# First version of a separable long convolution: on-chip filter network, Toeplitz products in split float32r, and a hand-synchronised four-engine pipeline

A Trainium2 kernel in raw Bass, reviewed for correctness before it was run.

## The reference

~~~python
import numpy as np
import jax
import jax.numpy as jnp
def _softmax(x, axis=-1):
    return jax.nn.softmax(x, axis=axis)
def _gelu(x):
    return jax.nn.gelu(x, approximate=True)
def _silu(x):
    return jax.nn.silu(x)
def _sigmoid(x):
    return jax.nn.sigmoid(x)
def _layernorm(x, axis=-1, eps=1e-5):
    m = jnp.mean(x, axis=axis, keepdims=True)
    v = jnp.var(x, axis=axis, keepdims=True)
    return (x - m) / jnp.sqrt(v + eps)
def _scatter_add(tgt, idx, src, axis=0):
    return tgt.at[idx].add(src)
def _segment_sum(src, seg, n):
    return jax.ops.segment_sum(src, seg, n)
kernel_name = 'mk_conv_seq_d1_conv_nhwc256_f4589f'
def setup_inputs(seed: int = 0):
    np.random.seed(seed)
    _w = jnp.asarray
    def _rec_inputs():
        import jax
        import jax.numpy as jnp
        _gk = jax.random.key(seed)
        x = -0.0003929 + 0.9999 * jax.random.normal(jax.random.fold_in(_gk, 1), (4, 64, 256, 256), jnp.float32)
        return x
    x = _rec_inputs()
    def _L0_conv_setup():
        import jax, jax.numpy as jnp
        import numpy as np
        import math
        B, D_MODEL, EMB, ORDER, SEQ = (4, 64, 33, 64, 256)
        TARGET, FAST_PCT, SLOW_PCT = (0.01, 0.3, 1.5)
        def _pos_emb(L, emb_dim):
            t = jnp.linspace(0.0, 1.0, L)[None, :, None]
            bands = (emb_dim - 1) // 2
            t_r = jnp.linspace(0.0, L - 1.0, L)[None, :, None]
            w = 2.0 * math.pi * t_r / L
            f = jnp.linspace(0.0001, bands - 1.0, bands)[None, None]
            zc = jnp.exp(-1j * f * w)
            z = jnp.concatenate([t, zc.real, zc.imag], axis=-1)
            return (z.astype(jnp.float32), t.astype(jnp.float32))
        def _implicit_filter(z, w1, b1, w2, b2, w3, b3, wo, freq, t, deltas):
            h = jnp.sin(freq * (z @ w1 + b1))
            h = jnp.sin(freq * (h @ w2 + b2))
            h = jnp.sin(freq * (h @ w3 + b3))
            h = h @ wo
            decay = jnp.exp(-t * jnp.abs(deltas))
            return h * decay
        key = jax.random.key(seed)
        ks = jax.random.split(key, 24)
        z, _ = _pos_emb(SEQ, EMB)
        def lin(k, fan_in, fan_out):
            return jax.random.normal(k, (fan_in, fan_out), jnp.float32) / np.sqrt(fan_in)
        inp = {'x': jax.random.normal(ks[0], (B, D_MODEL, SEQ, SEQ), jnp.float32), 'z': z, 'Xw1': lin(ks[1], EMB, ORDER), 'Xb1': jax.random.normal(ks[2], (ORDER,), jnp.float32) * 0.02, 'Xw2': lin(ks[3], ORDER, ORDER), 'Xb2': jax.random.normal(ks[4], (ORDER,), jnp.float32) * 0.02, 'Xw3': lin(ks[5], ORDER, ORDER), 'Xb3': jax.random.normal(ks[6], (ORDER,), jnp.float32) * 0.02, 'Xwo': lin(ks[7], ORDER, D_MODEL), 'Xfreq': jnp.ones((1, ORDER), jnp.float32), 'Yw1': lin(ks[8], EMB, ORDER), 'Yb1': jax.random.normal(ks[9], (ORDER,), jnp.float32) * 0.02, 'Yw2': lin(ks[10], ORDER, ORDER), 'Yb2': jax.random.normal(ks[11], (ORDER,), jnp.float32) * 0.02, 'Yw3': lin(ks[12], ORDER, ORDER), 'Yb3': jax.random.normal(ks[13], (ORDER,), jnp.float32) * 0.02, 'Ywo': lin(ks[14], ORDER, D_MODEL), 'Yfreq': jnp.ones((1, ORDER), jnp.float32), 'bias': jax.random.normal(ks[15], (D_MODEL,), jnp.float32), 'L': SEQ}
        return inp
    _L0_conv_all = _L0_conv_setup()
    _L0_conv_in = {k: v for k, v in _L0_conv_all.items() if k in ('z', 'Xw1', 'Xb1', 'Xw2', 'Xb2', 'Xw3', 'Xb3', 'Xwo', 'Xfreq', 'Yw1', 'Yb1', 'Yw2', 'Yb2', 'Yw3', 'Yb3', 'Ywo', 'Yfreq', 'bias', )}
    del _L0_conv_all
    return {
        "x": x,
        "L0_conv_z": _L0_conv_in["z"],
        "L0_conv_Xw1": _L0_conv_in["Xw1"],
        "L0_conv_Xb1": _L0_conv_in["Xb1"],
        "L0_conv_Xw2": _L0_conv_in["Xw2"],
        "L0_conv_Xb2": _L0_conv_in["Xb2"],
        "L0_conv_Xw3": _L0_conv_in["Xw3"],
        "L0_conv_Xb3": _L0_conv_in["Xb3"],
        "L0_conv_Xwo": _L0_conv_in["Xwo"],
        "L0_conv_Xfreq": _L0_conv_in["Xfreq"],
        "L0_conv_Yw1": _L0_conv_in["Yw1"],
        "L0_conv_Yb1": _L0_conv_in["Yb1"],
        "L0_conv_Yw2": _L0_conv_in["Yw2"],
        "L0_conv_Yb2": _L0_conv_in["Yb2"],
        "L0_conv_Yw3": _L0_conv_in["Yw3"],
        "L0_conv_Yb3": _L0_conv_in["Yb3"],
        "L0_conv_Ywo": _L0_conv_in["Ywo"],
        "L0_conv_Yfreq": _L0_conv_in["Yfreq"],
        "L0_conv_bias": _L0_conv_in["bias"],
    }
def reference(x, L0_conv_z, L0_conv_Xw1, L0_conv_Xb1, L0_conv_Xw2, L0_conv_Xb2, L0_conv_Xw3, L0_conv_Xb3, L0_conv_Xwo, L0_conv_Xfreq, L0_conv_Yw1, L0_conv_Yb1, L0_conv_Yw2, L0_conv_Yb2, L0_conv_Yw3, L0_conv_Yb3, L0_conv_Ywo, L0_conv_Yfreq, L0_conv_bias):
    import jax
    import jax.numpy as jnp
    def _L0_conv_ref(x, z, Xw1, Xb1, Xw2, Xb2, Xw3, Xb3, Xwo, Xfreq, Yw1, Yb1, Yw2, Yb2, Yw3, Yb3, Ywo, Yfreq, bias, L):
        import jax, jax.numpy as jnp
        import numpy as np
        import math
        B, D_MODEL, EMB, ORDER, SEQ = (4, 64, 33, 64, 256)
        TARGET, FAST_PCT, SLOW_PCT = (0.01, 0.3, 1.5)
        def _pos_emb(L, emb_dim):
            t = jnp.linspace(0.0, 1.0, L)[None, :, None]
            bands = (emb_dim - 1) // 2
            t_r = jnp.linspace(0.0, L - 1.0, L)[None, :, None]
            w = 2.0 * math.pi * t_r / L
            f = jnp.linspace(0.0001, bands - 1.0, bands)[None, None]
            zc = jnp.exp(-1j * f * w)
            z = jnp.concatenate([t, zc.real, zc.imag], axis=-1)
            return (z.astype(jnp.float32), t.astype(jnp.float32))
        def _implicit_filter(z, w1, b1, w2, b2, w3, b3, wo, freq, t, deltas):
            h = jnp.sin(freq * (z @ w1 + b1))
            h = jnp.sin(freq * (h @ w2 + b2))
            h = jnp.sin(freq * (h @ w3 + b3))
            h = h @ wo
            decay = jnp.exp(-t * jnp.abs(deltas))
            return h * decay
        d_model = x.shape[1]
        t = jnp.linspace(0.0, 1.0, L)[None, :, None].astype(jnp.float32)
        max_dec = math.log(TARGET) / FAST_PCT
        min_dec = math.log(TARGET) / SLOW_PCT
        deltas = jnp.linspace(min_dec, max_dec, d_model)[None, None].astype(jnp.float32)
        hx = _implicit_filter(z, Xw1, Xb1, Xw2, Xb2, Xw3, Xb3, Xwo, Xfreq, t, deltas)
        hy = _implicit_filter(z, Yw1, Yb1, Yw2, Yb2, Yw3, Yb3, Ywo, Yfreq, t, deltas)
        k = jnp.einsum('ijk,imk->ijmk', hx, hy)[0]
        k = jnp.transpose(k, (2, 0, 1))
        fft_size = 2 * L
        k_f = jnp.fft.rfft2(k, s=(fft_size, fft_size)) / fft_size
        u_f = jnp.fft.rfft2(x.astype(jnp.float32), s=(fft_size, fft_size))
        y = jnp.fft.irfft2(u_f * k_f, s=(fft_size, fft_size))[..., :L, :L]
        out = y + x * bias[:, None, None]
        return out.astype(x.dtype)
    def _gn(v, G=32, eps=1e-5):
        B_, H_, W_, C_ = v.shape
        g = v.reshape(B_, H_, W_, G, C_ // G)
        m = jnp.mean(g, axis=(1, 2, 4), keepdims=True)
        s = jnp.var(g, axis=(1, 2, 4), keepdims=True)
        return ((g - m) / jnp.sqrt(s + eps)).reshape(v.shape)
    def _ln_c(v, eps=1e-6):
        m = jnp.mean(v, axis=-1, keepdims=True)
        s = jnp.var(v, axis=-1, keepdims=True)
        return (v - m) / jnp.sqrt(s + eps)
    def _ln_t(v, eps=1e-5):
        m = jnp.mean(v, axis=-1, keepdims=True)
        s = jnp.var(v, axis=-1, keepdims=True)
        return (v - m) / jnp.sqrt(s + eps)
    def _to_tokens(v):
        B_, H_, W_, C_ = v.shape
        return v.reshape(B_, H_ * W_, C_)
    def _from_tokens(t, like):
        return t.reshape(like.shape)
    x = _L0_conv_ref(x, L0_conv_z, L0_conv_Xw1, L0_conv_Xb1, L0_conv_Xw2, L0_conv_Xb2, L0_conv_Xw3, L0_conv_Xb3, L0_conv_Xwo, L0_conv_Xfreq, L0_conv_Yw1, L0_conv_Yb1, L0_conv_Yw2, L0_conv_Yb2, L0_conv_Yw3, L0_conv_Yb3, L0_conv_Ywo, L0_conv_Yfreq, L0_conv_bias, 256)
    return x
_drawn_inputs = setup_inputs
def setup_inputs(seed=0):
    import zlib
    import numpy as np
    out = dict(_drawn_inputs(seed))
    spreads = {'L0_conv_Xfreq': (1.0, 0.6), 'L0_conv_Yfreq': (1.0, 0.6)}
    factors = {'L0_conv_z': 7.879,
     'L0_conv_Xw1': 7.804,
     'L0_conv_Xb1': 8.0,
     'L0_conv_Xw2': 7.846,
     'L0_conv_Xb2': 8.0,
     'L0_conv_Xw3': 7.545,
     'L0_conv_Xb3': 8.0,
     'L0_conv_Xwo': 7.489,
     'L0_conv_Yw1': 7.49,
     'L0_conv_Yb1': 8.0,
     'L0_conv_Yw2': 6.866,
     'L0_conv_Yb2': 8.0,
     'L0_conv_Yw3': 7.297,
     'L0_conv_Yb3': 8.0,
     'L0_conv_Ywo': 7.44}
    for name, (base, spread) in spreads.items():
        noise = np.random.default_rng([zlib.crc32(name.encode()), seed]).standard_normal(out[name].shape)
        drawn = base * np.exp(spread * noise) if base else spread * noise
        out[name] = jnp.asarray(drawn.astype(out[name].dtype))
    for name, factor in factors.items():
        out[name] = (out[name] * factor).astype(out[name].dtype)
    return out
~~~

## The kernel

A first version; none has passed the check yet.

The kernel evaluates both implicit-filter networks on chip, stores the reversed, zero-padded filter rows to DRAM, and loads them back as Toeplitz tiles through overlapping access patterns. Each 256×256 image is then convolved with two matrix products. The upper half of the contraction runs as three float32r products of high and low parts, and the lower half, which reaches only 128 output columns, runs in plain float32. Sync, PE, ACT and DVE are software-pipelined over rings of four PSUM banks, with eight images per loop trip and stage 1 running two images ahead of stage 2. DVE adds the bias term while it drains the second product.

~~~python
import math
from contextlib import ExitStack
import numpy as np
import concourse.bass as bass
from concourse import mybir
F32 = mybir.dt.float32
F32R = mybir.dt.float32r
ALU = mybir.AluOpType
ACT = mybir.ActivationFunctionType
P = 128
H = P
TWO_PI = 2.0 * math.pi
PI_A = 6.28125
PI_B = 0.0019350051879882812
PI_C = TWO_PI - PI_A - PI_B
ROUND = 1.5 * 2.0 ** 23
PI_INSIDE = 3.1415925
LAYERS = 3
RING = 4
BODY = 8
LEAD = 2
def decay_table(seq, channels, fft_size):
    t = np.linspace(0.0, 1.0, seq).astype(np.float32)
    deltas = np.linspace(math.log(0.01) / 1.5, math.log(0.01) / 0.3, channels).astype(np.float32)
    decay = np.exp(-(t[None, :] * np.abs(deltas)[:, None])).astype(np.float32)
    return np.concatenate([decay, decay / np.float32(fft_size)], axis=0)
def backwards(ap):
    step, count = ap.ap[-1]
    return bass.AP(ap.tensor, ap.offset + step * (count - 1), [*ap.ap[:-1], [-step, count]])
def build_program(nc, x, z_t, first_w, mid_w, out_w, columns, bias, decay, out):
    B, C, S, _ = x.shape
    E = z_t.shape[0]
    N = B * C
    ORDER = mid_w[0][0].shape[0]
    assert S == 2 * H and 2 * C == P and 2 * ORDER == P and B == RING and BODY == 2 * B
    ITERS = N // BODY
    PAIRS = BODY // 2
    GROW = S + P
    grev = nc.dram_tensor("filters_reversed", (P, GROW), F32, kind="Internal").ap()
    with ExitStack() as ctx:
        def sb(name, shape, dt=F32):
            return ctx.enter_context(nc.sbuf_tensor(name, shape, dt))
        def sem(name):
            return ctx.enter_context(nc.semaphore(name))
        zt = sb("zt", [P, S])
        w_first = sb("w_first", [P, ORDER])
        w_mid = sb("w_mid", [P, LAYERS - 1, ORDER])
        w_out = sb("w_out", [P, C])
        cols = sb("cols", [P, LAYERS + 1])
        decay_sb = sb("decay_sb", [P, S])
        bias_bc = sb("bias_bc", [P, C])
        angle = sb("angle", [P, S])
        turns = sb("turns", [P, S])
        whole = sb("whole", [P, S])
        red = sb("red", [P, 3, S])
        hidden = sb("hidden", [P, S])
        grow = sb("grow", [P, GROW])
        x_raw = sb("x_raw", [P, BODY, 2, S])
        x_hi = sb("x_hi", [P, RING, S], F32R)
        x_lo = sb("x_lo", [P, RING, S], F32R)
        z_hi = sb("z_hi", [P, RING, S], F32R)
        z_lo = sb("z_lo", [P, RING, S], F32R)
        z_raw = sb("z_raw", [P, RING, S])
        y_out = sb("y_out", [P, BODY, 2, S])
        t_stage = sb("t_stage", [P, 2, 2, S])
        t_hi = sb("t_hi", [P, 2, 2, S], F32R)
        t_lo = sb("t_lo", [P, 2, 2, S], F32R)
        t_raw = sb("t_raw", [P, 2, 2, H])
        psz = ctx.enter_context(nc.psum_tensor("psz", [P, RING, 2, S], F32))
        psy = ctx.enter_context(nc.psum_tensor("psy", [P, RING, 2, S], F32))
        params_landed = sem("params_landed")
        mlp_product = sem("mlp_product")
        mlp_step = sem("mlp_step")
        mlp_reduced = sem("mlp_reduced")
        mlp_sine = sem("mlp_sine")
        rows_ready = sem("rows_ready")
        rows_stored = sem("rows_stored")
        x_landed = [sem(f"x_landed{q}") for q in range(PAIRS)]
        t_landed = [sem(f"t_landed{q}") for q in range(2)]
        y_stored = [sem(f"y_stored{q}") for q in range(PAIRS)]
        t_hi_done = sem("t_hi_done")
        t_split = sem("t_split")
        x_hi_done = sem("x_hi_done")
        x_split = sem("x_split")
        z_product = sem("z_product")
        z_hi_done = sem("z_hi_done")
        z_lo_done = sem("z_lo_done")
        z_raw_done = sem("z_raw_done")
        y_product = sem("y_product")
        y_done = sem("y_done")
        halves = [slice(0, ORDER), slice(ORDER, P)]
        param_loads = [(bias_bc[:, :], bias.partition_broadcast(P)), (decay_sb[:, :], decay)]
        for f, rows in enumerate(halves):
            param_loads.append((zt[rows.start:rows.start + E, :], z_t))
            param_loads.append((w_first[rows.start:rows.start + E, :], first_w[f]))
            param_loads += [(w_mid[rows, l, :], mid_w[f][l]) for l in range(LAYERS - 1)]
            param_loads.append((w_out[rows, :], out_w[f]))
            param_loads += [(cols[rows, l:l + 1], columns[f][l]) for l in range(LAYERS + 1)]
        block = ctx.enter_context(nc.Block())
        @block.sync
        def _(sp):
            def load_x(channel, slot):
                for s in (slot, slot + 1):
                    src = x[s % B, bass.ds(channel, 1), :, :].rearrange("o (k p) j -> p (o k) j", p=P)
                    sp.dma_start(x_raw[:, s, :, :], src).then_inc(x_landed[slot // 2], 16)
            def store_y(channel, slot):
                for s in (slot, slot + 1):
                    dst = out[s % B, bass.ds(channel, 1), :, :].rearrange("o (k p) j -> p (o k) j", p=P)
                    sp.dma_start(dst, y_out[:, s, :, :]).then_inc(y_stored[slot // 2], 16)
            def load_t(channel, parity):
                src = bass.AP(grev.tensor, channel * GROW, [[1, P], [C * GROW, 2], [1, S]])
                sp.dma_start(t_stage[:, parity, :, :], src).then_inc(t_landed[parity], 16)
            for dst, src in param_loads:
                sp.dma_start(dst, src).then_inc(params_landed, 16)
            for slot in range(0, BODY, 2):
                load_x(slot // B, slot)
            sp.wait_ge(rows_ready, 2)
            sp.dma_start(grev, grow[:, :]).then_inc(rows_stored, 16)
            sp.wait_ge(rows_stored, 16)
            load_t(0, 0)
            load_t(1, 1)
            def iteration(i, last):
                if not last:
                    sp.wait_ge(t_split, 2 * i + 1)
                    load_t(2 * i + 2, 0)
                for m in range(1, BODY, 2):
                    sp.wait_ge(y_done, BODY * i + m + 1)
                    store_y(2 * i + m // B, m - 1)
                    if not last:
                        load_x(2 * i + 2 + m // B, m - 1)
                    if m == 1 and not last:
                        sp.wait_ge(t_split, 2 * i + 2)
                        load_t(2 * i + 3, 1)
            with sp.Fori(0, ITERS - 1) as i:
                iteration(i, False)
            iteration(ITERS - 1, True)
            for q in range(PAIRS):
                sp.wait_ge(y_stored[q], 32 * ITERS)
        @block.tensor
        def _(pe):
            pe.wait_ge(params_landed, 16 * len(param_loads))
            for l in range(LAYERS + 1):
                if l:
                    pe.wait_ge(mlp_sine, l)
                for rows in halves:
                    k = slice(rows.start, rows.start + E) if l == 0 else rows
                    w = w_first[k, :] if l == 0 else w_mid[k, l - 1, :] if l < LAYERS else w_out[k, :]
                    src = zt[k, :] if l == 0 else hidden[k, :]
                    mm = pe.matmul(psz[rows, l, 0, :], w, src, start=True, stop=True)
                mm.then_inc(mlp_product, 1)
            def product(ps, hi, lo, raw, parity, f):
                pe.matmul(ps, hi, t_hi[:, parity, f, :], start=True, stop=False)
                pe.matmul(ps, hi, t_lo[:, parity, f, :], start=False, stop=False)
                pe.matmul(ps, lo, t_hi[:, parity, f, :], start=False, stop=False)
                return pe.matmul(ps[:, 0:H], raw, t_raw[:, parity, f, :], start=False, stop=True)
            def stage1(i, m):
                s, parity = m % BODY, m // B % 2
                if m % 2 == 0:
                    pe.wait_ge(x_split, PAIRS * i + m // 2 + 1)
                if m % B == 0:
                    pe.wait_ge(t_split, 2 * i + m // B + 1)
                for jc in range(2):
                    j = slice(jc * P, jc * P + P)
                    mm = product(psz[:, s % RING, jc, :], x_hi[:, s % RING, j], x_lo[:, s % RING, j],
                                 x_raw[:, s, 1, j], parity, 0)
                mm.then_inc(z_product, 1)
            def stage2(i, m):
                s, parity = m % RING, m // B % 2
                pe.wait_ge(z_raw_done, BODY * i + m + 1)
                pe.wait_ge(z_lo_done, BODY * i + m + 1)
                for ic in range(2):
                    r = slice(ic * P, ic * P + P)
                    mm = product(psy[:, s, ic, :], z_hi[:, s, r], z_lo[:, s, r], z_raw[:, s, r], parity, 1)
                mm.then_inc(y_product, 1)
            for m in range(LEAD):
                stage1(0, m)
            def iteration(i, last):
                for m in range(BODY):
                    if not last or m + LEAD < BODY:
                        stage1(i, m + LEAD)
                    stage2(i, m)
            with pe.Fori(0, ITERS - 1) as i:
                iteration(i, False)
            iteration(ITERS - 1, True)
        @block.scalar
        def _(act):
            for l in range(LAYERS):
                act.wait_ge(mlp_reduced, l + 1)
                nc.scalar.activation(hidden[:, :], red[:, 2, :], ACT.Sin).then_inc(mlp_sine, 1)
            def split_t(channel, parity, landed):
                act.wait_ge(t_landed[parity], landed)
                nc.scalar.copy(t_raw[:, parity, :, :], t_stage[:, parity, :, H:S])
                nc.scalar.copy(t_hi[:, parity, :, :], t_stage[:, parity, :, :]).then_inc(t_hi_done, 1)
            def split_x(slot, landed):
                act.wait_ge(x_landed[slot // 2], landed)
                r = slot % RING
                nc.scalar.copy(x_hi[:, r:r + 2, :], x_raw[:, slot:slot + 2, 0, :]).then_inc(x_hi_done, 1)
            def evacuate(i, m):
                s = m % RING
                act.wait_ge(z_product, BODY * i + m + 1)
                nc.scalar.copy(z_hi[:, s, :], backwards(psz[:, s, 0, :])).then_inc(z_hi_done, 1)
                nc.scalar.copy(z_raw[:, s, :], backwards(psz[:, s, 1, :])).then_inc(z_raw_done, 1)
            split_x(0, 32)
            split_x(2, 32)
            split_t(0, 0, 16)
            for m in range(LEAD):
                evacuate(0, m)
            def iteration(i, last):
                for m in range(BODY):
                    if not last or m + LEAD < BODY:
                        evacuate(i, m + LEAD)
                    if m % 2 == 0 and not (last and m + RING >= BODY):
                        split_x((m + RING) % BODY, 32 * (i + 1 + (m + RING) // BODY))
                    if m == 0:
                        split_t(2 * i + 1, 1, 16 * (i + 1))
                    if m == B and not last:
                        split_t(2 * i + 2, 0, 16 * (i + 2))
            with act.Fori(0, ITERS - 1) as i:
                iteration(i, False)
            iteration(ITERS - 1, True)
        @block.vector
        def _(dve):
            steps = [0]
            def step(ins):
                steps[0] += 1
                ins.then_inc(mlp_step, 1)
                dve.wait_ge(mlp_step, steps[0])
            nc.vector.memset(grow[:, S:GROW], 0.0).then_inc(rows_ready, 1)
            dve.wait_ge(params_landed, 16 * len(param_loads))
            for l in range(LAYERS):
                dve.wait_ge(mlp_product, l + 1)
                step(nc.vector.tensor_scalar(angle[:, :], psz[:, l, 0, :], cols[:, l:l + 1],
                                             cols[:, LAYERS:LAYERS + 1], ALU.add, ALU.mult))
                step(nc.vector.tensor_scalar(turns[:, :], angle[:, :], 1.0 / TWO_PI, ROUND, ALU.mult, ALU.add))
                step(nc.vector.tensor_scalar(whole[:, :], turns[:, :], ROUND, None, ALU.subtract))
                step(nc.vector.scalar_tensor_tensor(out=red[:, 0, :], in0=whole[:, :], scalar=-PI_A,
                                                    in1=angle[:, :], op0=ALU.mult, op1=ALU.add))
                step(nc.vector.scalar_tensor_tensor(out=red[:, 1, :], in0=whole[:, :], scalar=-PI_B,
                                                    in1=red[:, 0, :], op0=ALU.mult, op1=ALU.add))
                step(nc.vector.scalar_tensor_tensor(out=red[:, 0, :], in0=whole[:, :], scalar=-PI_C,
                                                    in1=red[:, 1, :], op0=ALU.mult, op1=ALU.add))
                nc.vector.tensor_scalar(red[:, 2, :], red[:, 0, :], PI_INSIDE, -PI_INSIDE,
                                        ALU.min, ALU.max).then_inc(mlp_reduced, 1)
            dve.wait_ge(mlp_product, LAYERS + 1)
            nc.vector.tensor_tensor(backwards(grow[:, 0:S]), psz[:, LAYERS, 0, :], decay_sb[:, :],
                                    ALU.mult).then_inc(rows_ready, 1)
            def split_t(channel, parity):
                dve.wait_ge(t_hi_done, channel + 1)
                nc.vector.tensor_tensor(t_lo[:, parity, :, :], t_stage[:, parity, :, :],
                                        t_hi[:, parity, :, :].bitcast(F32), ALU.subtract).then_inc(t_split, 1)
            def split_x(pair, slot):
                dve.wait_ge(x_hi_done, pair + 1)
                r = slot % RING
                nc.vector.tensor_tensor(x_lo[:, r:r + 2, :], x_raw[:, slot:slot + 2, 0, :],
                                        x_hi[:, r:r + 2, :].bitcast(F32), ALU.subtract).then_inc(x_split, 1)
            def split_z(i, m):
                s = m % RING
                dve.wait_ge(z_hi_done, BODY * i + m + 1)
                nc.vector.tensor_tensor(z_lo[:, s, :], backwards(psz[:, s, 0, :]), z_hi[:, s, :].bitcast(F32),
                                        ALU.subtract).then_inc(z_lo_done, 1)
            def finish_y(i, m):
                dve.wait_ge(y_product, BODY * i + m + 1)
                if m % 2 == 0:
                    dve.wait_ge(y_stored[m // 2], 32 * i)
                nc.vector.scalar_tensor_tensor(out=y_out[:, m, :, :], in0=x_raw[:, m, :, :],
                                               scalar=bias_bc[:, bass.ds(2 * i + m // B, 1)],
                                               in1=backwards(psy[:, m % RING, :, :]),
                                               op0=ALU.mult, op1=ALU.add).then_inc(y_done, 1)
            split_x(0, 0)
            split_x(1, 2)
            split_t(0, 0)
            for m in range(LEAD):
                split_z(0, m)
            def iteration(i, last):
                for m in range(BODY):
                    if not last or m + LEAD < BODY:
                        split_z(i, m + LEAD)
                    if m % 2 == 0 and not (last and m + RING >= BODY):
                        split_x(PAIRS * i + (m + RING) // 2, (m + RING) % BODY)
                    if m == 0:
                        split_t(2 * i + 1, 1)
                    if m == B and not last:
                        split_t(2 * i + 2, 0)
                    finish_y(i, m)
            with dve.Fori(0, ITERS - 1) as i:
                iteration(i, False)
            iteration(ITERS - 1, True)
def kernel(**inputs):
    import concourse.bacc as _bacc
    from concourse.bass_utils import run_bass_kernel_spmd as _run
    nc = _bacc.Bacc("TRN2", target_bir_lowering=False, num_devices=1)
    arrays = {}
    def given(name, a):
        a = np.ascontiguousarray(a)
        arrays[name] = a
        return nc.dram_tensor(name, a.shape, mybir.dt.from_np(a.dtype), kind="ExternalInput").ap()
    x = np.asarray(inputs["x"])
    _, channels, seq, _ = x.shape
    def weight(f, name):
        return given(f"{f}{name}", inputs[f"L0_conv_{f}{name}"])
    def column(f, name):
        return given(f"{f}{name}", np.asarray(inputs[f"L0_conv_{f}{name}"]).reshape(-1, 1))
    args = [
        given("x_dram", x),
        given("z_t", np.asarray(inputs["L0_conv_z"])[0].T),
        [weight(f, "w1") for f in "XY"],
        [[weight(f, "w2"), weight(f, "w3")] for f in "XY"],
        [weight(f, "wo") for f in "XY"],
        [[column(f, n) for n in ("b1", "b2", "b3", "freq")] for f in "XY"],
        given("bias_dram", inputs["L0_conv_bias"]),
        given("decay", decay_table(seq, channels, 2 * seq)),
    ]
    out = nc.dram_tensor("out_dram", x.shape, mybir.dt.from_np(x.dtype), kind="ExternalOutput").ap()
    build_program(nc, *args, out)
    r = _run(nc, [arrays], core_ids=[0])
    return r.results[0]["out_dram"]
~~~

## The check

The check is the build for the chip, then a run in the instruction-level simulator with its race detector on. The run must end, and the outputs must be finite and agree with the reference within bounds. The ways it can end:

A. it passes
B. a data race: two accesses to the same memory (SBUF, PSUM or DRAM) that nothing orders, a PSUM bank conflict among them
C. a semaphore race: a wait that different increments can meet, or an increment or clear that is not ordered with a wait and can change what the wait sees
D. deadlock or hang: instructions wait on each other for ever, whether the build finds the cycle, the simulator stops, or the run times out
E. NaN or inf turns up in an output or on the way
F. wrong values: finite, but they differ from the reference by more than the check allows
G. a read of memory that was never written or still holds another tile's data, or an access out of bounds
H. the build refuses the kernel: no space, an operand or instruction that the hardware rules do not allow, or a check of the builder such as low-precision accumulation
I. the chip stops the program with an error

## The review, before the run

**Index algebra: safe.**
- `grow` holds h reversed followed by 128 zeros. `load_t` therefore gives T[p,s] = h[255-p-s], with largest index 127+255 = 382 < 384.
- Lower rows need T[p,s+128] for s < 128, which is `t_raw` into `ps[:, 0:H]`.
- `backwards` restores order for z and y. The 1/512 sits in the Y half of `decay_table`.

**Filter network: safe.**
- Every dependent DVE step waits on `mlp_step`. `hidden` and `red[:, 2, :]` are rewritten only after the chain `mlp_reduced`, `mlp_sine`, `mlp_product`.
- The four layers use four different banks, and the two matmuls of a layer write different quadrants.
- `PI_A` has few bits, so the reduction is exact enough. The clamp stays inside π.
- `zt` and `w_first` are read only on their 33 loaded rows per half.

**DMA counts: safe.**
- There are 20 parameter loads, and PE and DVE each wait for 320.
- Each `x_landed[q]` gains 32 per round; ACT waits 32(i+1) or 32(i+2), matching the slot.
- `t_landed` has one load in flight per parity. `y_stored` is waited at 32·i, and finally at 1024.
- `load_x` follows `y_done` for both slots of the pair, after every reader of `x_raw`.

**Ring reuse: safe.**
- stage1(m+4) follows stage2(m) on PE, and stage2(m) has waited on `z_raw_done` and `z_lo_done` for m. The psz bank is therefore drained.
- stage2(m+4) waits for split_z(m+4), which DVE issues after finish_y(m). This protects psy.
- ACT rewrites `x_hi`, `z_hi` and `t_hi` only after an `evacuate` whose `z_product` count puts the old PE readers in the past. For example, `split_t(2*i+1, 1, ...)` follows evacuate(i,2), hence stage2(i-1,7).
- The last trip drops the same work on all engines, and no cycle of waits appears.

**Accumulation: safe on the numbers.** The jc=1 group's `start=True` clears bits over the whole bank, but the jc=0 group is already finished and its data stay.

**Least trusted: the psz evacuation.** `psz` is `[P, RING, 2, S]` in F32, so one ring slot is 2·256·4 = 2048 bytes, exactly one bank. `psz[:, s, 0, :]` and `psz[:, s, 1, :]` are two halves of the same bank on the same partitions.

ACT does this:
`nc.scalar.copy(z_hi[:, s, :], backwards(psz[:, s, 0, :])).then_inc(z_hi_done, 1)`
and then at once `nc.scalar.copy(z_raw[:, s, :], backwards(psz[:, s, 1, :])).then_inc(z_raw_done, 1)`.

DVE's `split_z` waits only for `z_hi_done` and reads `psz[:, s, 0, :]`. For image 0, count 1 on `z_hi_done` releases DVE exactly when ACT begins reading the other half of bank 0. Nothing orders the two. `z_raw_done` is waited on only by PE.

The ACT copy of 256 elements takes a few hundred nanoseconds, so the overlap is the normal case, possible for all 256 images. The Trainium skill's PSUM page says that two engines on one bank and quadrant collide even when both only read, and even on disjoint columns; the chip then raises an error and the readers get wrong data. Making DVE wait on `z_raw_done`, or placing the two halves in different banks, would close this.

The remaining doubt is whether the race detector counts a read against a read as a bank conflict. If it counts only pairs with a write, no other unordered pair was found.

**Smaller doubts.** These are negative steps in hand-built access patterns, float32 and float32r matmuls in one group, the final `stop=True` covering only columns 0–127, and error amplification through three sine layers with weights scaled about 7.5 times.

Chances: A 0.27, B 0.56, C 0.02, D 0.02, E 0.01, F 0.04, G 0.02, H 0.04, I 0.02.

Forecast: B

## The result

The version failed with a data race.

~~~text
PsumBankConflict: PSUM bank conflict (core 0): DVE READ(psz) and the earlier Activation READ(psz) both use PSUM bank 0, partitions 0-31, and nothing orders them: the earlier instruction is Activation instruction #9 and engine DVE is only synchronized with Activation instructions through #8. Two engines may not access one 2048-byte PSUM bank within the same 32-partition quadrant at the same time, reads included and whether or not their bytes overlap (here partitions 0-127 on Activation and 0-127 on DVE): the bank is one single-ported RAM per partition and the hardware does not arbitrate. On trn2 the NEFF runs to completion and NRT reports TRAINIUM_NC_ERROR_TYPE_PSUM_COLLISION (NRT_EXEC_COMPLETED_WITH_ERR, code 1004), a colliding read can return corrupted data and a colliding Activation or DVE write is mostly dropped; measured for every pairing of a PE write, an Activation read or write and a DVE read or write in one block, clean across quadrants and across banks. Order the two with a semaphore wait, or put them on different banks. (neuron-cc's scheduler fences such pairs, in a pass concourse does not run; Tile serializes the accesses to each PSUM bank.)
Prior Instruction I-594 : ACT TensorCopy out=[dt.float32@z_raw_set:[[1024, 128], [1, 256]]] in=[dt.float32@psz_set+511:[[2048, 128], [-1, 256]]]  update:S[z_raw_done]++1
Current Instruction I-753 : DVE TensorTensor wait:S[z_hi_done]>=1 out=[dt.float32r@z_lo_set:[[1024, 128], [1, 256]]] in=[dt.float32@psz_set+255:[[2048, 128], [-1, 256]], dt.float32@z_hi_set:[[1024, 128], [1, 256]]] op=AluOpType.subtract  update:S[z_lo_done]++1
~~~

## The repair

A later version passed the same check. Against the failing version:

~~~diff
--- before.py
+++ after.py
@@ -85,7 +85,6 @@
         z_product = sem("z_product")
         z_hi_done = sem("z_hi_done")
         z_lo_done = sem("z_lo_done")
-        z_raw_done = sem("z_raw_done")
         y_product = sem("y_product")
         y_done = sem("y_done")
         halves = [slice(0, ORDER), slice(ORDER, P)]
@@ -166,7 +165,6 @@
                 mm.then_inc(z_product, 1)
             def stage2(i, m):
                 s, parity = m % RING, m // B % 2
-                pe.wait_ge(z_raw_done, BODY * i + m + 1)
                 pe.wait_ge(z_lo_done, BODY * i + m + 1)
                 for ic in range(2):
                     r = slice(ic * P, ic * P + P)
@@ -198,8 +196,8 @@
             def evacuate(i, m):
                 s = m % RING
                 act.wait_ge(z_product, BODY * i + m + 1)
+                nc.scalar.copy(z_raw[:, s, :], backwards(psz[:, s, 1, :]))
                 nc.scalar.copy(z_hi[:, s, :], backwards(psz[:, s, 0, :])).then_inc(z_hi_done, 1)
-                nc.scalar.copy(z_raw[:, s, :], backwards(psz[:, s, 1, :])).then_inc(z_raw_done, 1)
             split_x(0, 32)
             split_x(2, 32)
             split_t(0, 0, 16)
~~~

## Which parts matter

Each of these was run through the same check:

- only the part of the repair at lines 169 to 169 (from `pe.wait_ge(z_raw_done, BODY * i + m + 1)`) of the failing version: failed with a data race, as before
- only the part of the repair at lines 201 to 202 (from `nc.scalar.copy(z_hi[:, s, :], backwards(psz[:, s, 0, :])).then_inc(z_h`) of the failing version: deadlocked ("DeadlockException: Deadlock detected! / simulate(): machine quiescent with 7 timeline(s) still parked — deadlock: /   core 0 I-277: parked on SemWait { wait: SyncWait { sync_type: semaphore, id: 124, ant_name: Some("z_raw_done"), wait_mode: sem_ge_reg, wait_value: None, wait_reg: Some("PE_tmp_274") }, receive_overhead_ns: 12 }")
- the repair without its part at lines 88 to 88 (from `z_raw_done = sem("z_raw_done")`) of the failing version: passed the check

## Why

**Layout.** `psz` is declared `[P, RING, 2, S]` in F32. One ring slot therefore takes 2 × 256 × 4 = 2048 bytes, which is one PSUM bank. The halves `psz[:, s, 0, :]` and `psz[:, s, 1, :]` share that bank on all 128 partitions.

**The fault.** In `evacuate`, ACT copies half 0 to `z_hi` and increments `z_hi_done`. It then copies half 1 to `z_raw` and increments `z_raw_done`. In `split_z`, DVE runs `dve.wait_ge(z_hi_done, BODY * i + m + 1)` and reads half 0 again. The first copy thus releases DVE while ACT still has its second read of the same bank to do. Only PE waits on `z_raw_done`, so nothing orders DVE against that second copy.

**The message, counted out.** The instructions that ACT issues before the conflict are:
- #1 to #3: three `ACT.Sin` activations.
- #4 and #5: the copies of `split_x(0, 32)` and `split_x(2, 32)`.
- #6 and #7: the two copies of `split_t(0, 0, 16)`.
- #8 and #9: the `z_hi` and `z_raw` copies of `evacuate(0, 0)`.

This matches "only synchronized with Activation instructions through #8" and the earlier instruction being #9. The address `psz_set+511` with step -1 is half 1 of slot 0 read backwards (256 + 255). The address `psz_set+255` is half 0. The DVE wait `S[z_hi_done]>=1` is that of `split_z(0, 0)` in the prologue. No byte is shared; the conflict is over the bank.

**What removes it.** The cure is the new order inside `evacuate`. The `z_raw` copy goes first without an increment, and the `z_hi` copy goes last with `z_hi_done`. DVE's existing wait now covers both ACT reads of the bank. This orders the accesses rather than hiding them.

Removing `pe.wait_ge(z_raw_done, BODY * i + m + 1)` cures nothing by itself. That part alone failed with a data race as before. It has to accompany the new order because the reordered code no longer increments `z_raw_done`.

With only the reorder, PE's `stage2(0, 0)` comes after the `LEAD` prologue calls of `stage1` and `stage1(0, 2)`, and it waits for `z_raw_done` to reach 1. No instruction increments that semaphore any more. The deadlock report shows a wait on `z_raw_done`, with its value in a PE register.

PE still receives a complete `z_raw` without that wait. `z_lo_done` follows `z_hi_done`, and `z_hi_done` now follows the `z_raw` copy on ACT. The same chain protects the bank from `stage1` four images later.

The declaration `z_raw_done = sem("z_raw_done")` has no effect: the repair without its removal passed.

**Not settled.** Making DVE wait on `z_raw_done`, or giving the halves separate banks, is not run. What the later release of DVE costs in time is not shown either.

## On a chip

Yes, if the two reads overlap in time, which the failing code allows for every image. The Trainium skill's page "PSUM — Partial Sum Buffer" reports a ScalarE read against a VectorE read on one bank and quadrant, disjoint columns included, as raising `PSUM_COLLISION` (status 1004), with colliding readers mostly getting wrong data. This kernel itself was not run on a chip.

## The review in hindsight

The review was right in letter and in place. The deciding step was to compute the slot size, "2·256·4 = 2048 bytes, exactly one bank", and then ask which ACT instruction `z_hi_done` actually covers. It stated that count 1 releases DVE "exactly when ACT begins reading the other half of bank 0", and the tool named the same two instructions.

Its main open question was whether the detector counts a read against a read. The message answers it: "reads included and whether or not their bytes overlap".

Its two suggested cures differ from the repair, which reorders the ACT copies, and neither was run. The smaller doubts it listed, such as negative steps and mixed float32r and float32 groups, remain in the repaired code, which passed.

## What to carry to other kernels

When a PSUM tile is split into parts, compute bytes per part and see which parts share a 2048-byte bank. Semaphores must then order different engines by bank and quadrant, reads against reads included, not by address. If one engine reads a bank several times before handing it to another, put the handover increment on its last access. When a semaphore's only increment is dropped, redirect every wait on it, or drop the wait after checking that another chain gives the same order; a wait for a positive count that is left in place never resumes.
